# A change to a kernel

A Trainium2 kernel in Tile for eight cores. Each change is traced through the code before it is run; then its result is given, and at the end why.

## The inputs

From the reference program:

~~~python
kernel_name = 'mk_conv_seq_d1_conv_nchw512_372756'
_drawn_inputs = setup_float32
def setup_float32(seed: int = 0):
    np.random.seed(seed)
    _w = jnp.asarray
    def _rec_inputs():
        import jax
        import jax.numpy as jnp
        _gk = jax.random.key(0)
        x = 7.22e-05 + 1 * jax.random.normal(jax.random.fold_in(_gk, 1), (16, 512, 32, 32), jnp.float32)
        return x
    x = _rec_inputs()
    def _L0_conv_setup():
        import jax, jax.numpy as jnp
        import numpy as np
        NUM_GROUPS = 32
        EPS = 1e-06
        NUM_HEADS = 8
        def group_norm32(x, gamma, beta):
            b, c, h, w = x.shape
            xf = x.astype(jnp.float32).reshape(b, NUM_GROUPS, -1)
            mean = xf.mean(axis=-1, keepdims=True)
            var = xf.var(axis=-1, keepdims=True)
            xn = ((xf - mean) * jax.lax.rsqrt(var + EPS)).reshape(b, c, h, w)
            xn = xn * gamma[None, :, None, None] + beta[None, :, None, None]
            return xn.astype(x.dtype)
        key = jax.random.key(0)
        ks = jax.random.split(key, 4)
        b, c, h, w = (16, 512, 32, 32)
        x = jax.random.normal(ks[0], (b, c, h, w), dtype=jnp.float32)
        w_qkv = jax.random.normal(ks[1], (3 * c, c), dtype=jnp.float32) * (1.0 / np.sqrt(c))
        b_qkv = jnp.zeros((3 * c,), dtype=jnp.float32)
        w_proj = jax.random.normal(ks[2], (c, c), dtype=jnp.float32) * (1.0 / np.sqrt(c))
        b_proj = jnp.zeros((c,), dtype=jnp.float32)
        gamma = jnp.ones((c,), dtype=jnp.float32)
        beta = jnp.zeros((c,), dtype=jnp.float32)
        return {'x': x, 'w_qkv': w_qkv, 'b_qkv': b_qkv, 'w_proj': w_proj, 'b_proj': b_proj, 'gamma': gamma, 'beta': beta}
    _L0_conv_all = _L0_conv_setup()
    _L0_conv_in = {k: v for k, v in _L0_conv_all.items() if k in ('w_qkv', 'b_qkv', 'w_proj', 'b_proj', 'gamma', 'beta', )}
    del _L0_conv_all
    return {
        "x": x,
        "L0_conv_w_qkv": _L0_conv_in["w_qkv"],
        "L0_conv_b_qkv": _L0_conv_in["b_qkv"],
        "L0_conv_w_proj": _L0_conv_in["w_proj"],
        "L0_conv_b_proj": _L0_conv_in["b_proj"],
        "L0_conv_gamma": _L0_conv_in["gamma"],
        "L0_conv_beta": _L0_conv_in["beta"],
    }
def setup_float32(seed=0):
    import zlib
    import numpy as np
    out = dict(_drawn_inputs(seed))
    spreads = {'L0_conv_b_qkv': (0.0, 0.1),
     'L0_conv_b_proj': (0.0, 0.1),
     'L0_conv_gamma': (1.0, 0.2),
     'L0_conv_beta': (0.0, 0.1)}
    factors = {}
    for name, (base, spread) in spreads.items():
        noise = np.random.default_rng([zlib.crc32(name.encode()), seed]).standard_normal(out[name].shape)
        drawn = base * np.exp(spread * noise) if base else spread * noise
        out[name] = jnp.asarray(drawn.astype(out[name].dtype))
    for name, factor in factors.items():
        out[name] = (out[name] * factor).astype(out[name].dtype)
    return out
def setup_inputs():
    return {k: jnp.asarray(v).astype(jnp.bfloat16) for k, v in setup_float32(0).items()}
~~~

## The kernel

This version passes the check below.

~~~python
import concourse.bass as bass
import concourse.tile as tile
from concourse import mybir
from concourse.masks import make_identity
from concourse.libnrt import PhysicalAddress
from concourse.kernels.custom_comms.operand import get_peer_info
BF = mybir.dt.bfloat16
F32 = mybir.dt.float32
ACT = mybir.ActivationFunctionType
OP = mybir.AluOpType
ET = mybir.EngineType
L2P = {PhysicalAddress.from_phys(p).to_logical(): PhysicalAddress.from_phys(p) for p in range(128)}
NB = 2
NT = 4
HW = 1024
SCALE = 0.125
CYC = 3
RZ_LO = 1e-30
RZ_HI = 1e30
EPS = 1e-6
KORD = (0, 2, 3, 1)
LAG1 = (14, 14, 14, 14, 14, 14, 13, 13, 12, 11, 10, 9, 8, 6, 4, 2)
SLICES = {0: [(0, 512), (512, 512)], 1: [(0, 512), (512, 256), (768, 256)]}
def input_shard_spec():
    return {"x": (("core_a", "core_b", "hbm"), None, None, None)}
class Step:
    __slots__ = ("b", "si", "n0", "ns", "pair", "ms", "unit")
class Unit:
    __slots__ = ("b", "si", "n0", "ns", "pair", "steps", "idx", "ptiles")
def build_units():
    units = []
    for b in range(NB):
        combos = []
        for si, (n0, ns) in enumerate(SLICES[b]):
            for pair in range(4):
                combos.append((si, n0, ns, pair))
        for si, n0, ns, pair in combos:
            u = Unit()
            u.b, u.si, u.n0, u.ns, u.pair, u.idx = b, si, n0, ns, pair, len(units)
            u.steps = []
            u.ptiles = {}
            units.append(u)
    steps = []
    for u in units:
        per = 512 // u.ns
        for m0 in range(0, 8, per):
            s = Step()
            s.b, s.si, s.n0, s.ns, s.pair, s.unit = u.b, u.si, u.n0, u.ns, u.pair, u
            s.ms = list(range(m0, m0 + per))
            u.steps.append(len(steps))
            steps.append(s)
    return units, steps
def kernel(tc, ins, outs):
    nc = tc.nc
    out = outs[0]
    x, wqkv, bqkv = ins["x"], ins["L0_conv_w_qkv"], ins["L0_conv_b_qkv"]
    wproj, bproj = ins["L0_conv_w_proj"], ins["L0_conv_b_proj"]
    gamma, beta = ins["L0_conv_gamma"], ins["L0_conv_beta"]
    units, steps = build_units()
    pieces = [(b, si, n0, ns) for b in range(NB) for si, (n0, ns) in enumerate(SLICES[b])]
    LAST = pieces[-1][:2]
    parts = [(p[0], p[1], p[3], c0, c1) for p in pieces for c0, c1 in ([(0, 2), (2, 4)] if p[0] == 1 else [(0, 4)])]
    SBLAND = [(1, 1), (1, 2)]
    NEAR = [(1, 2, 3), (4, 5, 6, 7)]
    ALL = [(1, 2, 3, 4, 5, 6, 7)]
    sem_no = {}
    land = {}
    for b, si, ns, c0, c1 in parts:
        for g, ranks in enumerate(NEAR if b == 1 else ALL):
            sem_no[b, si, c0, g] = len(sem_no)
            if (b, si) not in SBLAND:
                land[b, si, c0, g] = nc.dram_tensor(f"land_{b}_{si}_{c0}_{g}", [len(ranks), (c1 - c0) * 128, ns], BF)
    redo = [nc.dram_tensor(f"redo_{b}", [8, 512, HW], BF) for b in range(NB)]
    from contextlib import ExitStack
    with ExitStack() as st:
        def pool(name, bufs=1, **kw):
            return st.enter_context(tc.tile_pool(name=name, bufs=bufs, **kw))
        const = pool("const")
        psS = pool("psS", 3, space=bass.MemoryType.PSUM)
        psM = pool("psM", 2, space=bass.MemoryType.PSUM)
        ppool = pool("ppool", 26)
        work = pool("work", 2)
        opool = pool("opool", 2)
        oopool = pool("oopool", 3)
        otpool = pool("otpool", 3)
        xs = [const.tile([128, NT, HW], BF, name=f"x{b}") for b in range(NB)]
        xn = [const.tile([128, NT, HW], BF, name=f"xn{b}") for b in range(NB)]
        wT = const.tile([128, NT, 1536], BF, name="wT")
        wpT = const.tile([128, NT, 512], BF, name="wpT")
        qk = [[const.tile([128, 2, HW], BF, name=f"qk{b}_{p}") for p in range(4)] for b in range(NB)]
        vv = [[const.tile([128, 8, 65], BF, name=f"v{b}_{m}") for m in range(8)] for b in range(NB)]
        ident = const.tile([128, 128], BF, name="ident")
        gmat = const.tile([128, 128], F32, name="gmat")
        par = const.tile([24, 128], BF, name="par")
        parT = const.tile([128, 24], F32, name="parT")
        gm1 = const.tile([128, 128], F32, name="gm1")
        bvb = const.tile([128, 512], BF, name="bvb")
        rzall = const.tile([128, 128], F32, name="rzall")
        def xsrc(b, t):
            return x[b, t * 128:(t + 1) * 128].rearrange("p h w -> p (h w)")
        for t, h in ((0, 1), (0, 0), (2, 0), (2, 1), (1, 0), (3, 0), (1, 1), (3, 1)):
            nc.sync.dma_start(out=xs[0][:, t, h * 512:(h + 1) * 512], in_=xsrc(0, t)[:, h * 512:(h + 1) * 512])
        nc.gpsimd.dma_start(out=par[0:4], in_=gamma.rearrange("(t p) -> t p", p=128))
        nc.gpsimd.dma_start(out=par[4:8], in_=beta.rearrange("(t p) -> t p", p=128))
        nc.gpsimd.dma_start(out=par[8:12], in_=bproj.rearrange("(t p) -> t p", p=128))
        nc.gpsimd.dma_start(out=par[12:24], in_=bqkv.rearrange("(t p) -> t p", p=128))
        for k in KORD:
            nc.sync.dma_start(out=wT[:, k, 0:1024], in_=wqkv[0:1024, k * 128:(k + 1) * 128], transpose=True)
        for k in range(NT):
            nc.sync.dma_start(out=wT[:, k, 1024:1536], in_=wqkv[1024:1536, k * 128:(k + 1) * 128], transpose=True)
        for k in range(NT):
            nc.sync.dma_start(out=wpT[:, k, :], in_=wproj[:, k * 128:(k + 1) * 128], transpose=True)
        nc.sync.dma_start(out=bvb[:], in_=bqkv[1024:1536].rearrange("(a n) -> a n", a=1).to_broadcast([128, 512]))
        nc.sync.dma_start(out=xs[1][:], in_=x[1].rearrange("(t p) h w -> p t (h w)", p=128))
        st.enter_context(tc.manual_schedule(engines={ET.PE, ET.DVE, ET.Activation, ET.Pool}))
        make_identity(nc, ident[:])
        nc.gpsimd.memset(gmat[:], 1.0 / 16)
        nc.gpsimd.affine_select(out=gmat[:].rearrange("p (g j) -> p g j", j=16), in_=gmat[:].rearrange("p (g j) -> p g j", j=16),
                                pattern=[[-16, 8], [0, 16]], compare_op=OP.is_ge, fill=0.0, base=0, channel_multiplier=1)
        nc.gpsimd.affine_select(out=gmat[:].rearrange("p (g j) -> p g j", j=16), in_=gmat[:].rearrange("p (g j) -> p g j", j=16),
                                pattern=[[16, 8], [0, 16]], compare_op=OP.is_ge, fill=0.0, base=15, channel_multiplier=-1)
        nc.gpsimd.tensor_scalar(gm1[:], gmat[:], 0.25, None, op0=OP.mult)
        for b in range(NB):
            for m in range(8):
                nc.gpsimd.memset(vv[b][m][:, :, 64:65], 1.0)
        def mm_tile(shape, dtype, name):
            return psM.tile(shape, dtype, name=name, tag="mm")
        wm = const.tile([128, 512], BF, name="wm")
        nc.vector.memset(wm[:], 0.0)
        epst = const.tile([128, 1], F32, name="epst")
        nc.vector.memset(epst[:], EPS)
        mhalf = const.tile([128, NT], F32, name="mhalf")
        nc.vector.memset(mhalf[:], -0.5)
        sq = const.tile([128, 1], F32, name="sq")
        nc.scalar.activation(sq[:], epst[:], ACT.Sqrt)
        def warm(n):
            wps = psS.tile([128, 2, 512], F32, name="wps", tag="s")
            for i in range(n):
                nc.tensor.matmul(wps[:, 0], wm[:, 0:128], wm[:], start=True, stop=True)
        gT, bT, bpT, bqT = parT[:, 0:4], parT[:, 4:8], parT[:, 8:12], parT[:, 12:24]
        shift = [const.tile([128, NT], F32, name=f"shift{b}") for b in range(NB)]
        st2s = const.tile([128, NT, 2], F32, name="st2s")
        gain = [const.tile([128, NT], F32, name=f"gain{b}") for b in range(NB)]
        raw = const.tile([128, NT, 5, 3], F32, name="raw")
        def stats0():
            nc.vector.memset(raw[:], 0.0)
            junk = xn[1][:, 0, 0:512]
            for t, h in ((0, 1), (2, 0), (3, 0)):
                src = xs[0][:, t, h * 512:(h + 1) * 512]
                nc.scalar.activation(junk, src, ACT.Identity, scale=1.0 / 256, accum_out=raw[:, t, 4, 1:2])
                nc.scalar.activation(junk, src, ACT.Square, accum_out=raw[:, t, 4, 2:3])
            for c, t, h in ((0, 0, 0), (0, 2, 1), (0, 1, 0), (2, 1, 1), (0, 3, 1)):
                nc.vector.bn_stats(raw[:, t, c:c + 2].rearrange("p a f -> p (a f)"), xs[0][:, t, h * 512:(h + 1) * 512])
            nc.vector.scalar_tensor_tensor(raw[:, :, 0:4, 0], raw[:, :, 0:4, 1], 256.0, raw[:, :, 0:4, 1], op0=OP.mult, op1=OP.mult)
            warm(16)
            gp = mm_tile([128, NT, 5, 3], F32, "gp")
            nc.tensor.matmul(gp[:].rearrange("p t c k -> p (t c k)"), gm1[:], raw[:].rearrange("p t c k -> p (t c k)"), start=True, stop=True)
            ptp = mm_tile([128, 24], BF, "ptp")
            nc.tensor.transpose(ptp[:], par[:], ident[0:24, 0:24])
            var = work.tile([128, NT], F32, name="var")
            gs = work.tile([128, NT, 2], F32, name="gs")
            nc.vector.tensor_reduce(gs[:, :, 0], gp[:, :, :, 1], axis=mybir.AxisListType.X, op=OP.add)
            nc.vector.tensor_reduce(gs[:, :, 1], gp[:, :, :, 0::2], axis=mybir.AxisListType.XY, op=OP.add)
            nc.vector.tensor_tensor(var[:], gs[:, :, 0], gs[:, :, 0], op=OP.mult)
            nc.vector.scalar_tensor_tensor(var[:], gs[:, :, 1], 1.0 / 256, var[:], op0=OP.mult, op1=OP.subtract)
            nc.vector.tensor_scalar(var[:], var[:], 0.0, None, op0=OP.max)
            rstd = work.tile([128, NT], F32, name="rstd")
            nc.scalar.activation(rstd[:], var[:], ACT.Sqrt, bias=epst[:])
            nc.vector.tensor_copy(parT[:], ptp[:])
            warm(5)
            nc.vector.reciprocal(rstd[:], rstd[:])
            nc.vector.tensor_tensor(gain[0][:], gT, rstd[:], op=OP.mult)
            nc.vector.tensor_tensor(shift[0][:], gs[:, :, 0], gain[0][:], op=OP.mult)
            nc.vector.tensor_tensor(shift[0][:], bT, shift[0][:], op=OP.subtract)
        def stat_tiles(b, t):
            bs = work.tile([128, 2, 6], F32, name=f"bs{t}")
            for h in range(2):
                nc.vector.bn_stats(bs[:, h], xs[b][:, t, h * 512:(h + 1) * 512])
            st2 = st2s[:, t]
            nc.vector.bn_aggr(st2, bs[:].rearrange("p a f -> p (a f)"))
            nc.vector.scalar_tensor_tensor(st2[:, 1:2], st2[:, 0:1], st2[:, 0:1], st2[:, 1:2], op0=OP.mult, op1=OP.add)
        def stat_fin(b):
            gp = mm_tile([128, NT, 2], F32, "gp")
            nc.tensor.matmul(gp[:].rearrange("p t k -> p (t k)"), gmat[:], st2s[:].rearrange("p t k -> p (t k)"), start=True, stop=True)
            var = work.tile([128, NT], F32, name="var")
            mean = work.tile([128, NT], F32, name="mean")
            nc.vector.tensor_copy(mean[:], gp[:, :, 0])
            nc.vector.tensor_tensor(var[:], mean[:], mean[:], op=OP.mult)
            nc.vector.tensor_tensor(var[:], gp[:, :, 1], var[:], op=OP.subtract)
            rstd = work.tile([128, NT], F32, name="rstd")
            nc.vector.tensor_scalar(var[:], var[:], 0.0, EPS, op0=OP.max, op1=OP.add)
            nc.gpsimd.tensor_tensor(rstd[:], var[:], mhalf[:], op=OP.pow)
            nc.gpsimd.tensor_tensor(gain[b][:], rstd[:], gT, op=OP.mult)
            nc.gpsimd.tensor_tensor(shift[b][:], mean[:], gain[b][:], op=OP.mult)
            nc.gpsimd.tensor_tensor(shift[b][:], bT, shift[b][:], op=OP.subtract)
        def xnorm(b, t, h=None):
            hs = slice(0, HW) if h is None else slice(h * 512, h * 512 + 512)
            g, f = gain[b][:, t:t + 1], shift[b][:, t:t + 1]
            if b == 0 and t == 1:
                nc.scalar.activation(xn[b][:, t, hs], xs[b][:, t, hs], ACT.Identity, bias=f, scale=g)
            else:
                (nc.gpsimd if b else nc.vector).tensor_scalar(xn[b][:, t, hs], xs[b][:, t, hs], g, f, op0=OP.mult, op1=OP.add)
        stats0()
        for h in range(2):
            for t in KORD:
                xnorm(0, t, h)
        def f_qk(b, pair, which, half):
            def go():
                ps = mm_tile([128, 512], F32, "qkps")
                ot = which * 4 + pair
                for k in KORD:
                    nc.tensor.matmul(ps[:], wT[:, k, ot * 128:(ot + 1) * 128], xn[b][:, k, half * 512:(half + 1) * 512],
                                     start=(k == KORD[0]), stop=(k == KORD[-1]))
                nc.vector.tensor_scalar(qk[b][pair][:, which, half * 512:(half + 1) * 512], ps[:], bqT[:, ot:ot + 1], None, op0=OP.add)
            return go
        def f_v(b, m):
            def go():
                ps = mm_tile([128, 512], F32, "vps")
                for k in range(NT):
                    nc.tensor.matmul(ps[:], xn[b][:, k, m * 128:(m + 1) * 128], wT[:, k, 1024:1536],
                                     start=(k == 0), stop=(k == NT - 1))
                nc.vector.tensor_tensor(vv[b][m][:, :, 0:64], ps[:].rearrange("p (h d) -> p h d", d=64),
                                        bvb[:].rearrange("p (h d) -> p h d", d=64), op=OP.add)
            return go
        o_tiles = {}
        oT_tiles = {}
        avs = {}
        zoff = [0]
        def f_av(u, es):
            nt = u.ns // 128
            ne = len(es)
            groups = [(q, e, j) for q, e in enumerate(es) for j in range(nt)]
            def mm(av, q, e, j, m, start, stop):
                c = (q * nt + j) * 65
                pt, off = u.ptiles[m]
                nc.tensor.matmul(av[:, c:c + 65], pt[:, e, off + j * 128: off + (j + 1) * 128],
                                 vv[u.b][m][:, u.pair * 2 + e, :], start=start, stop=stop)
            def evac(av):
                z0 = zoff[0]
                zoff[0] += ne * nt
                if es[0] == 0:
                    o_tiles[u.idx] = oopool.tile([128, nt, 128], BF, name="o", tag="o")
                rz = rzall[:, z0:z0 + ne * nt].rearrange("p (e n a) -> p e n a", e=ne, a=1)
                avv = av[:, 0:ne * nt * 65].rearrange("p (e n d) -> p e n d", e=ne, d=65)
                nc.vector.reciprocal(rz, avv[:, :, :, 64:65])
                ov = o_tiles[u.idx][:, :, es[0] * 64:(es[-1] + 1) * 64].rearrange("p n (e d) -> p e n d", e=ne)
                nc.vector.tensor_tensor(ov, avv[:, :, :, 0:64], rz.to_broadcast([128, ne, nt, 64]), op=OP.mult)
            def go():
                av = mm_tile([128, 512], F32, "av")
                for g in groups:
                    for m in range(8):
                        mm(av, *g, m, m == 0, m == 7)
                evac(av)
            def tail(between):
                av = mm_tile([128, 512], F32, "av")
                for m0, m1, fn in ((0, 4, between[0]), (4, 6, between[1]), (6, 8, None)):
                    for m in range(m0, m1):
                        for g in groups:
                            mm(av, *g, m, m == 0 and g == groups[0], m == 7 and g == groups[-1])
                    if fn:
                        fn()
                evac(av)
            go.tail = tail
            return go
        def f_tr(u):
            nt = u.ns // 128
            def go():
                key = (u.b, u.si)
                if key not in oT_tiles:
                    oT_tiles[key] = otpool.tile([128, 4, u.ns], BF, name=f"oT{u.ns}", tag="oT")
                tp = mm_tile([128, u.ns], BF, "trps")
                for j in range(nt):
                    nc.tensor.transpose(tp[:, j * 128:(j + 1) * 128], o_tiles[u.idx][:, j], ident[:])
                nc.vector.tensor_copy(oT_tiles[key][:, u.pair], tp[:])
            return go
        y_tiles = {}
        def f_proj(b, si, n0, ns, ct):
            def go():
                key = (b, si)
                if ct == 0:
                    y_tiles[key] = opool.tile([128, NT, ns], BF, name=f"y{ns}", tag="y")
                ps = mm_tile([128, ns], F32, "pjps")
                for k in range(NT):
                    nc.tensor.matmul(ps[:], wpT[:, k, ct * 128:(ct + 1) * 128], oT_tiles[key][:, k], start=(k == 0), stop=(k == NT - 1))
                nc.vector.scalar_tensor_tensor(y_tiles[key][:, ct], ps[:], bpT[:, ct:ct + 1], xs[b][:, ct, n0:n0 + ns], op0=OP.add, op1=OP.add)
                if ct == NT - 1:
                    send(b, si, n0, ns, (2 * b, NT))
                elif b == 1 and ct == 1:
                    send(b, si, n0, ns, (0, 2))
            return go
        for b, si, ns, c0, c1 in parts:
            for g in range(2):
                if (b, si) in SBLAND:
                    land[b, si, c0, g] = const.tile([128, len(NEAR[g]), c1 - c0, ns], BF, name=f"land_{b}_{si}_{c0}_{g}")
        flags = const.tile([1, 8, 16], F32, name="flags")
        cc = st.enter_context(tc.collective(replica_groups=[list(range(8))], shared_outs=[l[:] for l in land.values()] + [r[:] for r in redo] + [flags[:]],
                                            sems=len(sem_no) + 2))
        first = [True]
        outr = out.rearrange("(q b) c h w -> b q c (h w)", b=NB)
        outv = out.rearrange("(q b) (t p) h w -> b p q t (h w)", b=NB, p=128)
        def send(b, si, n0, ns, *halves):
            y = y_tiles[b, si]
            groups = NEAR if b == 1 else ALL
            for arm in tc.SwitchCoreId(engines=[ET.Pool, ET.SP], n=128):
                r = arm.logical % 8
                base = arm.logical - r
                if r != 0:
                    pi = get_peer_info(arm.pa, L2P[base])
                    g = [r in q for q in groups].index(True)
                    i = groups[g].index(r)
                    for c0, c1 in halves:
                        ld = land[b, si, c0, g]
                        cc.remote_dma(ld[:, i] if (b, si) in SBLAND else ld[i].rearrange("(t p) n -> p t n", p=128), y[:, c0:c1],
                                      remote_sem=cc.sems[sem_no[b, si, c0, g]], pid=pi.peer_pid,
                                      routing_id=pi.peer_routing_id, dma_engine_mask=pi.peer_dma_mask)
                else:
                    if first[0]:
                        cc.wait_entry_barrier(synchronizes=[])
                    for c0, c1 in halves:
                        nc.sync.dma_start(out=outv[b][:, 0, c0:c1, n0:n0 + ns], in_=y[:, c0:c1])
                    for c0, c1 in halves:
                        for g, ranks in enumerate(groups):
                            ld = land[b, si, c0, g]
                            tot = sum(bin(get_peer_info(L2P[base + q], arm.pa).peer_dma_mask).count("1") for q in ranks)
                            cc.wait_inc(cc.sems[sem_no[b, si, c0, g]], tot, acquire=[ld[:]])
                            q0, q1 = ranks[0], ranks[-1] + 1
                            if (b, si) in SBLAND:
                                for ct in range(c0, c1):
                                    nc.sync.dma_start(out=outv[b][:, q0:q1, ct, n0:n0 + ns], in_=ld[:, :, ct - c0])
                            else:
                                nc.sync.dma_start(out=outr[b][q0:q1, c0 * 128:c1 * 128, n0:n0 + ns], in_=ld[:])
            first[0] = False
        pre = {}
        def last_pre(cts):
            b, si, n0, ns = pieces[-1]
            if LAST not in y_tiles:
                y_tiles[LAST] = opool.tile([128, NT, ns], BF, name="ylast", tag="y")
            for ct in cts:
                ps2 = mm_tile([128, 2, 256], F32, "pl") if ct == 2 else psS.tile([128, 2, 512], F32, name="pl", tag="s")
                pre[ct] = ps2[:, 0, 0:ns]
                if ct % 2:
                    nc.tensor.matmul(pre[ct], ident[:], xs[b][:, ct, n0:n0 + ns], start=True, stop=False)
                for k in range(3):
                    nc.tensor.matmul(pre[ct], wpT[:, k, ct * 128:(ct + 1) * 128], oT_tiles[LAST][:, k], start=(k == 0 and ct % 2 == 0), stop=False)
        def last_fin():
            b, si, n0, ns = pieces[-1]
            y = y_tiles[LAST]
            for ct in range(NT):
                nc.tensor.matmul(pre[ct], wpT[:, 3, ct * 128:(ct + 1) * 128], oT_tiles[LAST][:, 3], start=False, stop=True)
                if ct % 2:
                    nc.scalar.activation(y[:, ct], pre[ct], ACT.Identity, bias=bpT[:, ct:ct + 1])
                else:
                    nc.vector.scalar_tensor_tensor(y[:, ct], pre[ct], bpT[:, ct:ct + 1], xs[b][:, ct, n0:n0 + ns], op0=OP.add, op1=OP.add)
            send(b, si, n0, ns, (0, 2), (2, 4))
        MM = 0.263
        fill = []
        avq = []
        other = {}
        nsteps = len(steps)
        first_unit = {}
        for u in units:
            first_unit.setdefault((u.b, u.pair), u.steps[0])
        bstart = {0: 0, 1: min(u.steps[0] for u in units if u.b == 1)}
        vdone = [0, 0]
        def add(rel, dl, cost, fn, vb=None, rank=0):
            fill.append([rel, dl, len(fill), cost, fn, vb, rank])
        B1REL = 30
        half1 = {}
        for u in units:
            if u.n0 >= 512:
                half1.setdefault((u.b, u.pair), u.steps[0])
        for b in range(NB):
            for pair in range(4):
                st0 = first_unit[b, pair]
                for half in range(2):
                    for which in (1, 0):
                        if b == 0 and pair == 0 and half == 0:
                            continue
                        dl = half1[b, pair] - 3 if (half == 1 and which == 0) else st0 + 4 * half - 3
                        add(0 if b == 0 else B1REL, dl, 4 * MM, f_qk(b, pair, which, half))
            for m in range(8):
                add(0 if b == 0 else B1REL, bstart[b] + 10 + m, 4 * MM, f_v(b, m), b)
        lastu = {}
        for u in units:
            lastu[u.b, u.si] = u
            end = u.steps[-1] + 1
            nt = u.ns // 128
            n = len(u.steps)
            for es in ([(0, 1)] if nt <= 2 else [(0,), (1,)]):
                i = 4 * len(avq) + 3
                avq.append((end, i + (LAG1[(i - 67) // 4] if i >= 64 else max(16, min(24, 24 - (i - 16) * 8 // 24))), u, f_av(u, es), es[-1] == 1))
        for t in range(NT):
            other.setdefault(12 + 3 * t, []).append(lambda t=t: stat_tiles(1, t))
        other.setdefault(24, []).append(lambda: stat_fin(1))
        for t in range(NT):
            other.setdefault(25, []).append(lambda t=t: xnorm(1, t))
        S = {}
        def emit_qk(s):
            stp = steps[s]
            t = psS.tile([128, 2, 512], F32, name="s", tag="s")
            S[s] = t
            for i, m in enumerate(stp.ms):
                for e in range(2):
                    q = qk[stp.b][stp.pair]
                    nc.tensor.matmul(t[:, e, i * stp.ns:(i + 1) * stp.ns], q[64 * e:64 * e + 64, 1, m * 128:(m + 1) * 128],
                                     q[64 * e:64 * e + 64, 0, stp.n0:stp.n0 + stp.ns], start=True, stop=True)
        def emit_exp(s):
            stp = steps[s]
            p = ppool.tile([128, 2, 512], BF, name="p", tag="p")
            nc.scalar.activation(p[:], S[s][:], ACT.Exp, scale=SCALE)
            for i, m in enumerate(stp.ms):
                stp.unit.ptiles[m] = (p, i * stp.ns)
        PAV = 1.06
        PJ0 = (66, 84)
        future = {}
        for u in units:
            e = max(a[1] for a in avq if a[2] is u)
            future["tr", u.idx] = (e + 2, u.ns // 128 * 0.066)
            if lastu[u.b, u.si] is u:
                for ct in range(4):
                    future["pj", u.b, u.si, ct] = (PJ0[u.si] + 2 * ct if u.b == 0 else e + 4 + CYC * (ct // 2), 4 * MM * u.ns / 512)
        def rate(s):
            items = [(a[1], PAV) for a in avq] + [(f[1], f[3]) for f in fill] + list(future.values())
            items.sort()
            best, w = 0.0, 0.0
            for d, c in items:
                w += c
                best = max(best, w / max(1, (min(d, nsteps) - s) // CYC + 1))
            return best
        later = []
        def emit_av(s):
            _, _, u, fn, last = avq.pop(0)
            later.append((2, fn))
            if last:
                d, c = future.pop(("tr", u.idx))
                add(s + 1, s + CYC, c, f_tr(u), rank=4)
                if lastu[u.b, u.si] is u and (u.b, u.si) != LAST:
                    for ct in range(4):
                        d, c = future.pop(("pj", u.b, u.si, ct))
                        add(s + CYC + 1 + (CYC if u.b and ct > 1 else 0), d if u.b == 0 else s + 2 * CYC + CYC * (ct // 2), c, f_proj(u.b, u.si, u.n0, u.ns, ct), rank=3)
        for which in (1, 0):
            f_qk(0, 0, which, 0)()
        f0 = min((f for f in fill if f[0] <= 0), key=lambda f: (f[1], f[2]))
        fill.remove(f0)
        f0[4]()
        for q in range(CYC):
            emit_qk(q)
        budget = 0.0
        for c0 in range(0, nsteps, CYC):
            cyc = range(c0, min(nsteps, c0 + CYC))
            s = cyc[-1]
            for q in cyc:
                emit_exp(q)
            budget = min(budget, 0.6) + rate(s)
            vready = [v == 8 for v in vdone]
            tr_done = False
            for q in cyc:
                for fn in other.pop(q, []):
                    fn()
            while True:
                cand = [f for f in fill if f[0] <= s and not (f[6] == 4 and tr_done)]
                f = min(cand, key=lambda f: (f[1], f[2])) if cand else None
                a = avq[0] if avq and avq[0][0] <= c0 + 1 and vready[avq[0][2].b] else None
                if f is not None and (f[1] <= s or (budget >= f[3] * 0.5 and not (a and a[1] <= f[1]))):
                    fill.remove(f)
                    if f[5] is not None:
                        vdone[f[5]] += 1
                    later.append((f[6], f[4]))
                    tr_done = tr_done or f[6] == 4
                    budget -= f[3]
                elif a is not None and (a[1] <= s or budget >= PAV / 2):
                    emit_av(s)
                    budget -= PAV
                else:
                    break
            for _, fn in sorted(later, key=lambda it: it[0]):
                fn()
            later.clear()
            for q in range(s + 1, min(nsteps, s + 1 + CYC)):
                emit_qk(q)
        assert len(avq) == 1, (len(avq), fill)
        for f in sorted(fill, key=lambda f: (f[1], f[2])):
            f[4]()
        fill.clear()
        last_pre((0, 2))
        fn = avq[0][3]
        emit_av(nsteps)
        later.clear()
        fn.tail((lambda: last_pre((1,)), None))
        last_pre((3,))
        for f in fill:
            f[4]()
        last_fin()
        g1 = const.tile([128, 128], F32, name="g1")
        g2 = const.tile([128, 128], F32, name="g2")
        gs = const.tile([128, 1], F32, name="gsum")
        ones = const.tile([128, 1], F32, name="ones")
        mine = const.tile([1, 16], F32, name="mine")
        tot = const.tile([1, 1], F32, name="tot")
        toti = const.tile([1, 1], mybir.dt.int32, name="toti")
        nc.vector.memset(ones[:], 1.0)
        nc.vector.tensor_scalar(g1[:], rzall[:], RZ_LO, None, op0=OP.is_ge)
        nc.vector.scalar_tensor_tensor(g2[:], rzall[:], RZ_HI, g1[:], op0=OP.is_le, op1=OP.mult)
        nc.vector.tensor_reduce(gs[:], g2[:], axis=mybir.AxisListType.X, op=OP.add)
        cnt = mm_tile([1, 1], F32, "cnt")
        nc.tensor.matmul(cnt[:], gs[:], ones[:], start=True, stop=True)
        nc.vector.tensor_copy(mine[:], cnt[:].to_broadcast([1, 16]))
        fsem = cc.sems[len(sem_no)]
        inc = cc.remote_dma_broadcast_einops(flags[:], mine[:], remote_sem=fsem, repeat="R p f -> S p R f")
        cc.wait_inc(fsem, inc, acquire=[flags[:]])
        nc.vector.tensor_reduce(tot[:], flags[:, :, 0], axis=mybir.AxisListType.X, op=OP.add)
        nc.vector.tensor_copy(toti[:], tot[:])
        good = nc.values_load(toti[0:1, 0:1])
        def slow(b):
            y = xn[b]
            with tc.For_i(0, HW, 128) as n0:
                oT = otpool.tile([128, 4, 128], BF, name="oTs", tag="oT")
                for pair in range(4):
                    o = oopool.tile([128, 1, 128], BF, name="os", tag="o")
                    qs = work.tile([128, 128], BF, name="qs")
                    nc.vector.tensor_copy(qs[:], qk[b][pair][:, 0, bass.ds(n0, 128)])
                    for e in range(2):
                        h = slice(64 * e, 64 * e + 64)
                        sc = psS.tile([128, 2, 512], F32, name="sc", tag="s")
                        for m in range(2):
                            nc.tensor.matmul(sc[:, m], qs[h], qk[b][pair][h, 1, m * 512:(m + 1) * 512], start=True, stop=True)
                        scf = sc[:].rearrange("p a f -> p (a f)")
                        mx = work.tile([128, 1], F32, name="mx")
                        nc.vector.tensor_reduce(mx[:], scf, axis=mybir.AxisListType.X, op=OP.max)
                        nc.vector.tensor_scalar(mx[:], mx[:], -SCALE, None, op0=OP.mult)
                        p = ppool.tile([128, 2, 512], BF, name="ps", tag="p")
                        pf = p[:].rearrange("p a f -> p (a f)")
                        nc.scalar.activation(pf, scf, ACT.Exp, scale=SCALE, bias=mx[:])
                        pt = mm_tile([128, 8, 128], BF, "pts")
                        for m in range(8):
                            nc.tensor.transpose(pt[:, m], pf[:, m * 128:(m + 1) * 128], ident[:])
                        pts = ppool.tile([128, 8, 128], BF, name="ptsb", tag="p")
                        nc.vector.tensor_copy(pts[:], pt[:])
                        av = mm_tile([128, 512], F32, "avs")
                        for m in range(8):
                            nc.tensor.matmul(av[:, 0:65], pts[:, m], vv[b][m][:, pair * 2 + e, :], start=(m == 0), stop=(m == 7))
                        rz = work.tile([128, 1], F32, name="rzs")
                        nc.vector.reciprocal(rz[:], av[:, 64:65])
                        nc.vector.tensor_scalar(o[:, 0, h], av[:, 0:64], rz[:], None, op0=OP.mult)
                    tp = mm_tile([128, 128], BF, "tps")
                    nc.tensor.transpose(tp[:], o[:, 0], ident[:])
                    nc.vector.tensor_copy(oT[:, pair], tp[:])
                for ct in range(NT):
                    ps = mm_tile([128, 128], F32, "pjs")
                    for k in range(NT):
                        nc.tensor.matmul(ps[:], wpT[:, k, ct * 128:(ct + 1) * 128], oT[:, k], start=(k == 0), stop=(k == NT - 1))
                    nc.vector.scalar_tensor_tensor(y[:, ct, bass.ds(n0, 128)], ps[:], bpT[:, ct:ct + 1], xs[b][:, ct, bass.ds(n0, 128)], op0=OP.add, op1=OP.add)
        def resend():
            recv = cc.sems[len(sem_no) + 1]
            for arm in tc.SwitchCoreId(engines=[ET.Pool, ET.SP], n=128):
                r = arm.logical % 8
                base = arm.logical - r
                if r != 0:
                    pi = get_peer_info(arm.pa, L2P[base])
                    for b in range(NB):
                        cc.remote_dma(redo[b][r].rearrange("(t p) n -> p t n", p=128), xn[b][:], remote_sem=recv, pid=pi.peer_pid,
                                      routing_id=pi.peer_routing_id, dma_engine_mask=pi.peer_dma_mask)
                else:
                    tot_r = sum(bin(get_peer_info(L2P[base + q], arm.pa).peer_dma_mask).count("1") for q in range(1, 8))
                    for b in range(NB):
                        nc.sync.dma_start(out=outv[b][:, 0], in_=xn[b][:])
                    cc.wait_inc(recv, NB * tot_r, acquire=[r_[:] for r_ in redo])
                    for b in range(NB):
                        nc.sync.dma_start(out=outr[b][1:8], in_=redo[b][1:8])
        with tc.If(good != 8 * 128 * 128, preferred_fallthrough_block=False):
            for b in range(NB):
                slow(b)
            resend()
~~~

## The check

Each version is built for the chip and then run in the instruction-level simulator with its race detector on. The run must end, and the outputs must be finite and agree with the reference within bounds. A version can fail by a data race, a semaphore race, a deadlock, NaN or inf, wrong values, a read of memory that it has not written, or a refusal by the build. The simulator fills memory that was never written with NaN and refuses most reads of bytes that still belong to an earlier tile. Tile gives a tile its slot at its first write; tiles of one tag take their slots in the order in which the code first writes them, while other ready work may be reordered; a deadlock over slots is found when the kernel is built.

## Change 1, to the kernel above

~~~diff
--- before.py
+++ after.py
@@ -19,7 +19,7 @@
 RZ_HI = 1e30
 EPS = 1e-6
 KORD = (0, 2, 3, 1)
-LAG1 = (14, 14, 14, 14, 14, 14, 13, 13, 12, 11, 10, 9, 8, 6, 4, 2)
+LAG1 = (14, 14, 14, 14, 14, 14, 12, 10, 10, 11, 10, 9, 8, 6, 4, 2)
 SLICES = {0: [(0, 512), (512, 512)], 1: [(0, 512), (512, 256), (768, 256)]}
 def input_shard_spec():
     return {"x": (("core_a", "core_b", "hbm"), None, None, None)}
~~~

### Trace

1. One hunk. `LAG1[6:9]` goes from `13, 13, 12` to `12, 10, 10`. No tile, bank, semaphore or shape is named. The values enter through `i + (LAG1[(i - 67) // 4] ...)`, the AV deadline, and through `future`.

2. Indices. Batch 0 gives 16 AV entries, then (1,0) gives 8, (1,1) 4 and (1,2) 4, so there are 32. Indices 6, 7, 8 have i = 91, 95, 99: unit 11 e0, unit 11 e1, and unit 12. Deadlines move 104→103, 108→105, 111→109; those after stay 114, 117, 120, 123, 125, 127, 129. For (1,0), the future projections move from 112, 112, 115, 115 to 109, 109, 112, 112.

3. Does an earlier AV read unfinished P tiles? `avq[0][0] <= c0 + 1` still gates on the unit's end (96 for unit 11, 100 for unit 12). For slots, 26 P tiles are released sooner or by the same deadline as before. Closed.

4. Can the assertion `len(avq) == 1` break? The last entry ends at 128, above 127, so it stays; the entry before it is forced at s=127. Closed.

5. Does every transpose precede the projection that reads it? `f_tr` enters with rel s+1, deadline s+3, rank 4; only one per cycle passes `tr_done`. `f_proj` of batch 1 enters with rel s+4, deadline s+6, rank 3. In one cycle `sorted(later, key=lambda it: it[0])` runs rank 3 before rank 4. So if a unit's last transpose slips to the second cycle after its AV, the projection runs first. A slip needs a backlog of transposes.

6. The schedule by hand near the end, with work due by 90 taken as done and near-zero carry at s=92. Costs: AV 1.06, projection or q 1.052, transpose 0.264 (0.132 for ns 256). s=92: AV93, q93. s=95: transpose 9, AV97, q97. s=98: AV101, q101, about 0.26 left. These are the same under both tables apart from the carry.

7. Changed version. s=101: prefix to 109 gives 6.86/3 = 2.29, budget 2.55; transpose 10, AV103, AV105; 0.16 left. s=104: rate 4.48/2 = 2.24; transpose 11, q105, AV109 (unit 12); 0.03 left. s=107: transpose 12 and projections 0, 1 of (1,0). Transpose 11 ran at 104, so (1,0) is safe. s=110: projections 2, 3; about 0.03 left, below 0.53, so no AV.

8. s=113: remaining 12.55 over 6 cycles, budget 2.12. AV114 (unit 13, end 104) and AV117 (unit 14, end 108 ≤ 112) both go, adding two transposes together. s=116: transpose 13 only, then AV120 (unit 15, end 112 ≤ 115) with about 0.9 left. That adds transpose 15 and the (1,1) projections with rel 120, deadline 122.

9. s=119: transpose 14 wins the one place. s=122: transpose 15 and projections ct=0, 1 are all forced. Rank sorting runs `f_proj` first, so its k=3 matmul reads `oT_tiles[key][:, 3]` before unit 15's `tensor_copy(oT_tiles[key][:, u.pair], tp[:])`. That quarter of the new oT tile has no writer yet; its slot may hold an earlier oT's bytes.

10. Does the old table show the same in this hand run? s=101: transpose 10, AV104, q105. s=104: AV108, AV111. s=107: transpose 11, AV114, leaving 0.79, clipped to 0.6. s=110: budget about 2.85, transpose 12, two projections, 0.62 left, so AV117 goes. s=113: transpose 13 and two projections. s=116: transpose 14 and AV120. s=119: transpose 15; s=122: projections. The order holds there, which agrees with the passing check.

11. Sensitivity. The carry at s=92 is assumed. Raising it by 0.45 leaves the changed table with AV114 and AV117 together at 113 and the same collision. If AV114 fell at 110, AV117 and AV120 could pair at 113 and collide at 119. Semaphore totals do not depend on the table.

12. Weighing. The riskiest access is the (1,1) projection's k=3 read of oT. The hand schedule places it ahead of its only writer, so Tile has no earlier write to order it behind. The likely first failure is a read of unwritten or stale tile bytes; the remaining doubt is the assumed scheduler state at s=92.

Verdict before the run: it reads memory that it has not written, or goes out of bounds (chance of passing: 20 in 100).

### Result

The version read memory that it had not written, or went out of bounds.

~~~text
concourse.bass_interp.WorkerFailure: Worker process crashed during simulation: 1 (exit code 1), 3 (exit code 1), 5 (exit code 1), 6 (exit code 1), 7 (exit code 1)
Worker 1 raised RuntimeError: Attempt to read data for sbuf tensor oT256_2741 (id: 199) accessed memory that's potentially conflicting with
- oT512_756 (line 270, id: 104)
(The other workers' errors are in this exception's `raised`, and on stderr.)
~~~

## Trying a fix

Step 9 found it: likely the (1,1) projection reads `oT256_2741` before unit 15's copy, meeting the bytes of `oT512_756`, the earlier `tag="oT"` tile. The repair must order projections behind their transposes, both within a cycle and across a transpose backlog, while leaving `LAG1` alone.

~~~diff
--- before.py
+++ after.py
@@ -438,5 +438,5 @@
                     for ct in range(4):
                         d, c = future.pop(("pj", u.b, u.si, ct))
-                        add(s + CYC + 1 + (CYC if u.b and ct > 1 else 0), d if u.b == 0 else s + 2 * CYC + CYC * (ct // 2), c, f_proj(u.b, u.si, u.n0, u.ns, ct), rank=3)
+                        add(s + CYC + 1 + (CYC if u.b and ct > 1 else 0), d if u.b == 0 else s + 2 * CYC + CYC * (ct // 2), c, f_proj(u.b, u.si, u.n0, u.ns, ct), rank=5)
         for which in (1, 0):
             f_qk(0, 0, which, 0)()
@@ -459,5 +459,6 @@
                     fn()
             while True:
-                cand = [f for f in fill if f[0] <= s and not (f[6] == 4 and tr_done)]
+                cand = [f for f in fill if f[0] <= s and not (f[6] == 4 and tr_done)
+                        and not (f[6] == 5 and any(g[6] == 4 and g[1] < f[0] for g in fill))]
                 f = min(cand, key=lambda f: (f[1], f[2])) if cand else None
                 a = avq[0] if avq and avq[0][0] <= c0 + 1 and vready[avq[0][2].b] else None
~~~

Rank 5 puts a projection after the transpose of its cycle. The gate holds it while any transpose with a deadline before its release is queued; its own piece's transposes always have one. AVs still come first, so live `o` tiles should not grow except through a shifted budget. Remaining risks are a projection pushed into the final drain, which sorts by deadline, or another fault that the first one hid. Chance of passing: 87 in 100.

The patched version passed the check.

The run confirms that the patched version builds and passes the race and value checks; it was not run on a chip. The patch cures the fault and keeps the new `LAG1`. It gives up emitting projections ahead of their cycle's transpose, in batch 0 too. No run tested rank 5 or the gate alone, so neither is proven. "AVs still come first" holds against transposes and projections; `f_qk` and `f_v` have rank 0.

## Why change 1 failed

A batch-1 projection of ct 0 or 1 becomes eligible by the fixed delay `s + CYC + 1` after its piece's last AV, while `tr_done` takes one transpose per cycle and `sorted(later, key=lambda it: it[0])` placed projections first. Nothing checked that the producer had been emitted. Only the old deadlines protected the read.

A chip would be harmed: by the code, the matmul is traced before the copy that should feed it, so it would multiply stale attention output into `out`.

The trace in hindsight. The forecast was right. Steps 5 and 9 decided it, with the pairing at s=113 in step 8, whose recount holds.

Step 5, "enters with rel s+4, deadline s+6", is false for ct 2 and 3: these get s+7 and s+9. Step 8's "rel 120, deadline 122" is false for the same two, which get 123 and 125; ct 0 and 1, the ones that collide, have the values it gives.

Step 6, "projection or q 1.052", holds for ns 512 only: by `4 * MM * u.ns / 512` a projection of (1,1) or (1,2) costs 0.526. The 12.55 of step 8 uses the right value.

Step 10, "budget about 2.85", is false. At s=110 two transposes and two projections are due, 2.368 in one cycle, so with the clipped 0.6 the budget is 2.97 and 0.73 is left, not 0.62; AV117 still goes.

Steps 6 to 11 rested on an assumed state at s=92. The failing run shows an oT256 tile read over an earlier tile's bytes, and the patched version's pass agrees with the ordering fault; neither fixes the exact cycle.

To carry over. When deadlines of a build-time scheduler are retuned, check whether each consumer is gated on its producers having been emitted or only on an assumed delay, and run the cycles where a one-per-cycle limit can delay a producer into its consumer's cycle.
